# A change to a kernel

A Trainium2 kernel in raw Bass. Each change is traced through the code before it is run; then its result is given, and at the end why.

## The inputs

From the reference program:

~~~python
kernel_name = 'mk_perceiver_d1_seqx_r4_85c551'
~~~

The reference program's inputs, by name, type and shape:

~~~text
x: float32 [64, 32, 256]
ctx_1024: float32 [64, 257, 256]
L0_xattn_Wq: float32 [256, 256]
L0_xattn_bq: float32 [256]
L0_xattn_Wk: float32 [256, 256]
L0_xattn_bk: float32 [256]
L0_xattn_Wv: float32 [256, 256]
L0_xattn_bv: float32 [256]
L0_attn_Wq: float32 [256, 256]
L0_attn_bq: float32 [256]
L0_attn_Wk: float32 [256, 256]
L0_attn_bk: float32 [256]
L0_attn_Wv: float32 [256, 256]
L0_attn_bv: float32 [256]
L0_attn_Wo: float32 [256, 256]
L0_attn_bo: float32 [256]
L0_ffn_gate_W: float32 [256, 8]
L0_ffn_W1: float32 [8, 256, 512]
L0_ffn_b1: float32 [8, 512]
L0_ffn_W2: float32 [8, 512, 256]
L0_ffn_b2: float32 [8, 256]
~~~

## The kernel

This version passes the check below. Parts that the changes do not touch are left out, as marked.

~~~python
from contextlib import ExitStack
import numpy as np
import concourse.bass as bass
from concourse import mybir
ALU = mybir.AluOpType
ACT = mybir.ActivationFunctionType
AX = mybir.AxisListType
F32 = mybir.dt.float32
BF16 = mybir.dt.bfloat16
I32 = mybir.dt.int32
U32 = mybir.dt.uint32
P = 128
B, T, D = 64, 32, 256
S = 257
H, DH = 16, 16
E, HID = 8, 512
N = B * T
GB = P // T
G = N // P
# ... lines 20 to 25 left out
LOOK = 12
RING = 4
TABLE = TILES
SLOTS = E * N + TABLE * P
EARLY = LOOK
# ... lines 31 to 86 left out
    def count(self, before=0):
        return self.i * 2 + (self.c + 1 - before)
    def visits(self):
        return self.i + (self.c // 2 + 1)
    def index(self):
        return self.i * 2 + self.c
class Tile:
    def __init__(self, i, c):
        self.i, self.c, self.pair, self.ring, self.slot = i, c, c % 2, c % RING, c % LOOK
    def index(self):
        return self.i * LOOK + self.c
    def count(self, before=0):
        return self.i * LOOK + (self.c + 1 - before)
# ... lines 100 to 103 left out
    def pair_visits(self, before=0):
# ... lines 105 to 128 left out
def group(n):
    return Group(n // 2, n % 2)
def early(n):
    return Tile(0, n)
# ... lines 133 to 143 left out
def perceiver_layer(nc, x, ctx, consts, slots_init, xWq, xbq, xWk, xbk, xWvT, xbv, WqT, bq, WkT, bk, WvT, bv, WoT, bo,
# ... lines 145 to 147 left out
    with ExitStack() as stack:
# ... lines 149 to 236 left out
        earlier = sb("earlier", [P, P], BF16)
# ... lines 238 to 266 left out
        table = sb("table", [1, 2, TABLE], I32)
        w1 = sb("w1", [P, E, DC, HID])
        w2 = sb("w2", [P, E, HID // P, D])
        b1_cols = sb("b1_cols", [P, E, HID // P])
        w1_now = ctx_in[:, 0].rearrange("p b s d -> p (b s d)").rearrange("p (t c n) -> p t c n", t=2, c=DC)
# ... lines 272 to 283 stand in the diff
        w = TOP * GC * D
        choices = [c.rearrange("p (k g d) -> p k g d", k=TOP, g=GC) for c in (
            unused[:, 0:w], unused[:, w:2 * w], k_heads[:].rearrange("p c h n -> p (c h n)"),
            v_heads[:].rearrange("p b c h w -> p (b c h w)")[:, 0:w])]
        turn = [ps("turn0"), ps("turn1")]
        xa = [ps("xa0"), ps("xa1")]
        pair = ps("sa01", (P, 2, 512))
        sa = [pair[:, 0], pair[:, 1], ps("sa2")]
        att = pair[:, :, 0:D].rearrange("p r (h k) -> p r h k", k=T)
# ... lines 293 to 301 left out
        def turn_bank(t):
            return turn[0] if isinstance(t.i, int) and t.index() < EARLY else turn[t.pair]
        def down_bank(t):
            return turn[1] if isinstance(t.i, int) and t.index() < APART else exp_bank[t.pair]
# ... lines 306 to 312 left out
        names = ("stats1 mv1 eps1 rstd1 xn1 xn1T_ps xn1T_ready x_bv_ready qbk0 qkT_ps qkT_ready "
                 "turned ctxT_ready scores smax_ready ebias_ready probs_ready recip1 probsT_ps probsT_ready "
                 "mix_ps mix_ready mixT_ps mixT_ready xv_ps x1_ready "
                 "stats2 mv2 eps2 rstd2 xn2_ready xn2T_ps xn2T_ready x1_bo_ready k_ps q_ps v_ps qT_ready bvo_ps bo_ready last_ps last_ready "
                 "k_heads_ready v_heads_ready att_ps att_max_ready att_sub_ready att_exp_ready "
                 "att_scale_ready attT_ps attT_ready y_ps y_ready yT_ps yT_ready o_ps x2_ready "
                 "stats3 mv3 eps3 rstd3 xn3_ready x3_ready "
                 "xn3T_ps xn3T_ready logits_ps logit_bias_ready gate_exp_ready "
# ... lines 321 to 327 stand in the diff
        scattered = [sem("scattered0"), sem("scattered1")]
        ids_loaded = [sem(f"ids_loaded{n}") for n in range(LOOK)]
        gathered = [sem(f"gathered{n}") for n in range(RING)]
        scattered_out = [sem("scattered_out0"), sem("scattered_out1")]
        choice_loaded = [sem(f"choice_loaded{n}") for n in range(COMBINE)]
# ... lines 333 to 344 left out
        def _(sp):
            sp.dma_start(raw_wq[:], xWq.rearrange("(c p) d -> p c d", p=P)).then_inc(xw_in, 16)
            sp.dma_start(raw_wk[:], xWk.rearrange("(c p) d -> p c d", p=P)).then_inc(xw_in, 16)
            def load_x(g):
                sp.dma_start(x_in[:, g.p], x[bass.ds(g.index() * P, P)]).then_inc(x_loaded[g.p], 16)
            def load_context(g):
                src = ctx[bass.ds(g.index() * GB, GB)]
# ... lines 352 to 354 left out
            def load_last_rows(g):
                src = ctx[bass.ds(g.index() * GB, GB)]
                sp.dma_start(ctx_last[:, g.p], src[:, S - 1:S].broadcast_to([GB, T, D])).then_inc(last_loaded[g.p], 16)
# ... lines 358 to 369 left out
            with nc.allow_non_contiguous_dma(reason="bias columns"):
# ... lines 371 to 377 left out
            sp.dma_start(xbv_rows[:], xbv.unsqueeze(0).broadcast_to([P, D])).then_inc(rows_in, 16)
            sp.dma_start(bo_rows[:], bo.unsqueeze(0).broadcast_to([P, D])).then_inc(rows_in, 16)
# ... lines 380 to 386 left out
            with nc.allow_non_contiguous_dma(reason="bias columns"):
# ... lines 388 to 391 left out
            def load_routing(a):
# ... lines 393 to 398 left out
                if a.index() in (2, 3):
                    with nc.allow_non_contiguous_dma(reason="bias columns"):
                        for m in range(a.index() % 2 * 2, a.index() % 2 * 2 + 2):
                            sp.dma_start(b1_cols[:, :, m], b1[:, m * P:(m + 1) * P].rearrange("e p -> p e")).then_inc(exp_b_in, 16)
            def store(d):
                sp.wait_ge(s["xn3_ready"], d.count())
                sp.dma_start(normed_rows[bass.ds(d.index() * P, P)], xn3[:, d.p]).then_inc(rows_stored[d.p], 16)
            def load_expert(a):
# ... lines 407 to 409 left out
                if a.p == 1:
                    sp.dma_start(b2_rows[:, e].rearrange("p e n -> p (e n)"), b2[e].broadcast_to([P, D])).then_inc(exp_b_in, 16)
            def slot(a, b, d, c, f):
                following = a is not None and not (isinstance(a.i, int) and a.index() + 2 >= G)
# ... lines 414 to 424 left out
            def load_ids(t, first):
                sp.dma_start(ids[:, t.slot], slots[bass.ds(first, P)]).then_inc(ids_loaded[t.slot], 16)
# ... lines 427 to 436 left out
            for n in range(EARLY, TILES):
                done = early(n - LOOK)
                sp.wait_ge(scattered_out[done.pair], done.pair_visits() * 16)
                load_ids(Tile(n // LOOK, n % LOOK), first_slot(early(n)))
            def load_chunk(q):
                wait_scattered(sp, tiles_until(q))
                wait(sp, s["combined"], q + 1 - CHUNKS)
# ... lines 444 to 446 left out
            def store_chunk(q):
                sp.wait_ge(s["combined"], q + 1)
# ... lines 449 to 455 left out
        def _(pool):
# ... lines 457 to 462 left out
            def rstd_of(g, n):
                pool.wait_ge(s[f"mv{n}"], g.count())
                nc.gpsimd.tensor_tensor(var_eps[:, n - 1], mean_var[:, n - 1, 1:2], eps[:], ALU.add).then_inc(s[f"eps{n}"], 1)
                pool.wait_ge(s[f"eps{n}"], g.count())
                nc.gpsimd.tensor_tensor(rstd[:, n - 1], var_eps[:, n - 1], power[:], ALU.pow).then_inc(s[f"rstd{n}"], 1)
            def residual1(g):
                pool.wait_ge(x_loaded[g.p], g.visits() * 16)
                nc.gpsimd.tensor_tensor(x_bv[:, g.p], x_in[:, g.p], xbv_rows[:], ALU.add).then_inc(s["x_bv_ready"], 1)
# ... lines 471 to 483 left out
            def residual2(a):
# ... lines 485 to 487 left out
                nc.gpsimd.tensor_tensor(x1_bo[:, a.p], x1[:, a.p], bo_rows[:], ALU.add).then_inc(s["x1_bo_ready"], 1)
            def residual3(d):
                pool.wait_ge(s["xn3_ready"], d.count())
                nc.gpsimd.tensor_tensor(x3[:, bass.ds(d.index(), 1)], x2[:, d.p].unsqueeze(1), xn3[:, d.p].unsqueeze(1), ALU.add).then_inc(s["x3_ready"], 1)
# ... lines 492 to 513 left out
            def gather(t):
# ... lines 515 to 521 left out
                if isinstance(t.i, int) and RING <= t.index() < EARLY + RING:
                    pool.wait_ge(s["xgT_ps"], t.count(RING))
                wait_apart(pool, ids_loaded[t.slot], t.slot_visits() * 16, pool_passed)
                nc.gpsimd.indirect_dma_start(
                    out=xg[:, t.ring], out_offset=None, in_=rows,
                    in_offset=bass.IndirectOffsetOnAxis(ap=ids[:, t.slot, 0:1], axis=0)).then_inc(gathered[t.ring], 16)
            def gather_after(t):
                pool.wait_ge(s["xgT_ps"], t.count())
                gather(t.ahead(RING))
            def scatter_out(t):
                wait_apart(pool, s["exp_scaled_ready"], t.count(), pool_passed)
                nc.gpsimd.indirect_dma_start(
                    out=choice_rows, out_offset=bass.IndirectOffsetOnAxis(ap=ids[:, t.slot, 2:3], axis=0),
                    in_=exp_scaled[:, t.pair], in_offset=None).then_inc(scattered_out[t.pair], 16)
# ... lines 536 to 549 left out
        def _(act):
            act.wait_ge(fused, 1)
            nc.scalar.activation(wqk[:], xa[0][:].rearrange("p (c d) -> p c d", c=DC), ACT.Copy, scale=SCALE).then_inc(fused_copied, 1)
# ... lines 553 to 555 left out
            def with_bias(dst, bank, bias, ready, done, g):
                act.wait_ge(s[ready], g.count())
                for c in range(DC):
                    last = nc.scalar.activation(dst[:, c], bank[:, c * P:(c + 1) * P], ACT.Identity, bias=bias[:, c:c + 1])
# ... lines 560 to 563 left out
            def turned_last(g):
# ... lines 565 to 568 left out
                nc.scalar.copy(ctxT[:, g.p, :, :, S - 1],
                               last_keysT[:, :, bass.ds(g.index() * GB, GB)].rearrange("p c b -> p b c")).then_inc(s["ctxT_ready"], 1)
            def flat(ap):
                return ap[:].rearrange("p c t -> p (c t)")
            def norm1T(a):
                copy_out(flat(xn1T), xa[0], D, "xn1T_ps", "xn1T_ready", a)
            def norm2T(b):
                copy_out(flat(xn2T), sa[0], D, "xn2T_ps", "xn2T_ready", b)
            def norm3T(c):
                copy_out(flat(xn3T), gp, D, "xn3T_ps", "xn3T_ready", c)
            def queries(a):
                if isinstance(a.i, int) and a.index() == 0:
                    act.wait_ge(bias_copied, 3)
                with_bias(qkT, xa[1], bqk, "qkT_ps", "qkT_ready", a)
# ... lines 583 to 597 left out
            def cross_exp(a):
                act.wait_ge(s["ebias_ready"], a.count())
                nc.scalar.activation(probs[:], xa[0][:, 0:S], ACT.Exp, bias=ebias[:],
                                     accum_out=ssum[:, 0:1]).then_inc(s["probs_ready"], 1)
            def cross_probsT(a):
                copy_out(flat(probsT), xa[1], D, "probsT_ps", "probsT_ready", a)
            def cross_mixT(a):
                copy_out(flat(mixT), xa[0], D, "mixT_ps", "mixT_ready", a)
            def gates_exp(c):
                act.wait_ge(s["logit_bias_ready"], c.count())
                nc.scalar.activation(gate_exp[:], gp[:, 3 * P:3 * P + E], ACT.Exp, bias=logit_bias[:],
# ... lines 609 to 624 left out
            def slot(a, b, d, c, f):
                if b is None:
                    run((cross_exp, a), (queries, f), (turned0, f), (cross_probsT, a), (turned1, f), (turned_last, f), (cross_mixT, a),
                        (turned2, f), (turned3, f))
                    return
                own = None if isinstance(a.i, int) and a.index() == 1 else a
                run((norm1T, own), (self_weightsT, d), (norm3T, c), (queries, own), (turned0, f), (norm2T, b), (cross_exp, a), (gates_exp, c),
                    (cross_probsT, a), (turned1, f), (self_yT, d), (cross_mixT, a), (turned_last, f), (turned2, f), (turned3, f),
# ... lines 633 to 642 stand in the diff
                    current_w1(after)
                    expert_xT(after)
            def current_w1(t):
                if isinstance(t.i, int) and t.index() == 0:
                    act.wait_ge(w1_in, E * 16)
                    act.wait_ge(s["table_ready"], 1)
                if isinstance(t.i, int) and t.index() == EARLY:
                    act.wait_ge(s["table_ready"], 3)
                e = act.value_load(table[0:1, 0, bass.ds(t.index(), 1)], min_val=0, max_val=E - 1)
                wait(act, s["hid_ps"], t.count(2))
                nc.scalar.copy(w1_now[:, t.pair].unsqueeze(1), w1[:, bass.ds(e, 1)]).then_inc(s["w1_ready"], 1)
            def expert_xT(t):
                if isinstance(t.i, int) and 2 <= t.index() <= EARLY + 1:
                    act.wait_ge(s["hid_ps"], t.count(2))
                act.wait_ge(s["xgT_ps"], t.count())
                nc.scalar.copy(xgT[:, t.pair], turn_bank(t)[:, 0:D].rearrange("p (c t) -> p c t", c=DC)).then_inc(s["xgT_ready"], 1)
            run((norm3T, group(12)), (self_weightsT, group(13)), (norm1T, group(15)), (queries, group(15)), (norm2T, group(14)),
                (gates_exp, group(12)), (cross_exp, group(15)), (cross_probsT, group(15)), (self_yT, group(13)), (cross_mixT, group(15)),
                (current_w1, early(0)), (current_w1, early(1)), (self_exp, group(14)), (expert_xT, early(0)), (expert_xT, early(1)),
                (values, group(14)), (norm2T, group(15)), (self_weightsT, group(14)), (norm3T, group(13)), (expert_xT, early(2)),
# ... lines 663 to 670 stand in the diff
                (current_w1, early(13)), (expert_xT, early(12)), (relu, early(10)), (relu, early(11)), (expert_xT, early(13)))
            tiles(act, step)
            wait_scattered(act, TILES)
            act.wait_ge(s["combined"], COMBINE - CHUNKS)
            load_choice(act, 1, COMBINE - 1)
        @block.vector
        def _(dve):
# ... lines 678 to 690 left out
            def bias_score(g):
                dve.wait_ge(s["xn1"], g.count())
                nc.vector.tensor_tensor_reduce(out=xn1_bk[:], in0=xn1[:, g.p], in1=wqbk_rows[:], scale=1.0, scalar=0.0,
                                               op0=ALU.mult, op1=ALU.add, accum_out=qbk[:, g.p, 0:1]).then_inc(s["qbk0"], 1)
            def bias_score_end(g):
                dve.wait_ge(s["qbk0"], g.count())
                nc.vector.tensor_tensor(qbk[:, g.p, 1:2], qbk[:, g.p, 0:1], bqbk[:], ALU.add)
# ... lines 698 to 711 left out
            def constant_tables(a):
# ... lines 713 to 715 left out
                nc.vector.tensor_copy(v_heads[:, :, :, :, DH].rearrange("p b c h -> p (b c) h"),
                                      vhead_mask.unsqueeze(1).broadcast_to([P, GB * H // HQ, HQ])).then_inc(s["tables_set"], 1)
                nc.vector.tensor_copy(k_ropes[:], k_rope.unsqueeze(2).broadcast_to([P, HQ, GB, T])).then_inc(s["tables_set"], 1)
                dve.wait_ge(s["tables_set"], 3)
            def gate_sum_of(c):
                dve.wait_ge(s["gate_exp_ready"], c.count())
                nc.vector.reciprocal(gate_sum[:, 1:2], gate_sum[:, 0:1]).then_inc(s["gate_recip"], 1)
            def gates_of(c):
                dve.wait_ge(s["gate_recip"], c.count())
                nc.vector.tensor_scalar(gates[:], gate_exp[:], gate_sum[:, 1:2], None, ALU.mult).then_inc(s["gates_ready"], 1)
            def largest_gates(c):
                wait_apart(dve, s["gates_ready"], c.count(), dve_passed)
                nc.vector.max(top_gates[:], gates[:]).then_inc(s["top_gates_ready"], 1)
            def largest_experts(c):
                wait_apart(dve, s["top_gates_ready"], c.count(), dve_passed)
                nc.vector.max_index(top_experts[:], top_gates[:], gates[:]).then_inc(s["top_index"], 1)
                nc.vector.tensor_scalar(top_sum[:, 0:1], top_gates[:, 0:1], top_gates[:, 1:2], 1e-8, ALU.add, ALU.add).then_inc(s["top_sum_ready"], 1)
            def weights_sum(c):
# ... lines 734 to 737 left out
            def chosen_rows(c):
# ... lines 739 to 742 left out
            def routed_rows(c):
                dve.wait_ge(s["chosen_ready"], c.count() * TOP)
                nc.vector.tensor_tensor(routed[:], chosen[:, 0], chosen[:, 1], ALU.add).then_inc(s["routed_ready"], 1)
            def slot_rows(c):
# ... lines 747 to 749 left out
                nc.vector.tensor_copy(slot_row[:, c.p, :, 0:3:2].unsqueeze(1), tokens[:, bass.ds(c.index(), 1)]).then_inc(s["row_ready"], 1)
            def routed_sum(c):
                dve.wait_ge(s["routed_ready"], c.count())
                nc.vector.tensor_tensor(routed_before[:, 1 - c.p], routed_before[:, c.p], routed[:], ALU.add).then_inc(s["routed_sum"], 1)
            def gate_places(c):
# ... lines 755 to 758 left out
                if isinstance(c.i, int) and c.index() == EARLY_GROUPS - 1:
                    nc.vector.tensor_scalar(counts[:], gp[0:1, 3 * P + 2 * E:3 * P + 3 * E], 1.0 - P, None, ALU.add).then_inc(s["table_step"], 1)
                nc.vector.tensor_tensor(places[:], gp[:, 3 * P + E:3 * P + 2 * E], cst[:, C_FIRST:C_FIRST + E], ALU.add).then_inc(s["places_ready"], 1)
            def own_places(c):
# ... lines 763 to 765 left out
                for k in range(TOP):
                    nc.vector.tensor_tensor_reduce(out=own_place[:, k], in0=chosen[:, k], in1=places[:], scale=1.0, scalar=0.0,
                                                   op0=ALU.mult, op1=ALU.add, accum_out=place[:, k:k + 1]).then_inc(s["place_ready"], 1)
            def own_slots(c):
                dve.wait_ge(s["place_ready"], c.count() * TOP)
                nc.vector.tensor_copy(place_slot[:, c.p], place[:]).then_inc(s["place_slot_ready"], 1)
            def queries_of(b):
# ... lines 773 to 781 left out
                if isinstance(b.i, int) and b.index() == 0:
                    dve.wait_ge(s["bvo_ps"], 1)
                    dve.wait_ge(rows_in, 48)
                    nc.vector.tensor_tensor(bo_rows[:], gp[:, 0:D], bo_rows[:], ALU.add).then_inc(s["bo_ready"], 1)
            def keys_of(b, k):
                dve.wait_ge(s["k_ps"], b.count())
                nc.vector.scalar_tensor_tensor(
                    out=k_heads[:, k], in0=sa[0][:, D + k * P:D + (k + 1) * P].unsqueeze(1).broadcast_to([P, HQ, P]),
                    scalar=b_cols[:, 1, k:k + 1], in1=k_ropes[:].rearrange("p h b t -> p h (b t)"),
                    op0=ALU.add, op1=ALU.mult).then_inc(s["k_heads_ready"], 1)
            def cross_largest(a):
                dve.wait_ge(s["scores"], a.count())
                nc.vector.tensor_reduce(smax[:], xa[0][:, 0:S], AX.X, ALU.max, negate=True).then_inc(s["smax_ready"], 1)
            def cross_bias(a):
                dve.wait_ge(s["smax_ready"], a.count())
                nc.vector.tensor_scalar(ebias[:], smax[:], qbk[:, a.p, 1:2], qbk[:, a.p, 1:2], ALU.subtract, ALU.add).then_inc(s["ebias_ready"], 1)
# ... lines 798 to 800 left out
            def less_largest(b):
# ... lines 802 to 805 left out
            def logits_largest(c):
# ... lines 807 to 811 left out
            def cross_mix(a):
                dve.wait_ge(last_loaded[a.p], a.visits() * 16)
                dve.wait_ge(s["mix_ps"], a.count())
                nc.vector.scalar_tensor_tensor(out=mix[:], in0=ctx_last[:, a.p], scalar=probs[:, S - 1:S],
                                               in1=xa[0][:, 0:D], op0=ALU.mult, op1=ALU.add).then_inc(s["mix_ready"], 1)
            def cross_end(a):
# ... lines 818 to 820 left out
                nc.vector.scalar_tensor_tensor(out=x1[:, a.p], in0=xa[1][:, 0:D], scalar=ssum[:, 1:2], in1=x_bv[:, a.p],
                                               op0=ALU.mult, op1=ALU.add).then_inc(s["x1_ready"], 1)
# ... lines 823 to 829 left out
            def self_scaled(d):
                heads = sa[2][:, 0:H * (DH + 1)].rearrange("p (h w) -> p h w", w=DH + 1)
                dve.wait_ge(s["att_scale_ready"], d.count())
                nc.vector.tensor_tensor(as_heads(y[:], H, DH), heads[:, :, 0:DH],
                                        att_scale[:].unsqueeze(2).broadcast_to([P, H, DH]), ALU.mult).then_inc(s["y_ready"], 1)
            def self_end(d):
# ... lines 836 to 839 left out
                nc.vector.tensor_tensor(x2[:, d.p], sa[2][:, 0:D], x1_bo[:, d.p], ALU.add).then_inc(s["x2_ready"], 1)
            def norm3(d):
# ... lines 842 to 845 left out
            def normed3(d):
# ... lines 847 to 849 left out
            def keys_first(b):
# ... lines 851 to 857 left out
            def mean3(d):
# ... lines 859 to 872 left out
            def tiles_of_experts(done):
# ... lines 874 to 878 left out
                nc.vector.tensor_reduce(tile_count[:], started[:], AX.X, ALU.add).then_inc(s["table_step"], 1)
# ... lines 880 to 882 left out
                nc.vector.tensor_scalar(row_skip[:], tile_count[:], -float(P), float(N), ALU.mult, ALU.add).then_inc(s["table_step"], 1)
                dve.wait_ge(s["table_step"], done + 4)
                nc.vector.tensor_reduce(tile_end[:], up_to[:], AX.X, ALU.add).then_inc(s["table_step"], 1)
                dve.wait_ge(s["table_step"], done + 6)
                return done + 6
            def tiles_passed(done):
                n = EARLY
                nc.vector.tensor_tensor(passed[:, 0:n, 0:E], tile_number[:, 0:n].unsqueeze(2).broadcast_to([1, n, E]),
                                        tile_end[:].unsqueeze(1).broadcast_to([1, n, E]), ALU.is_ge).then_inc(s["table_step"], 1)
                dve.wait_ge(s["table_step"], done + 1)
                nc.vector.tensor_tensor(passed_rows[:, 0:n, 0:E], passed[:, 0:n, 0:E], row_skip[:].unsqueeze(1).broadcast_to([1, n, E]),
                                        ALU.mult).then_inc(s["table_step"], 1)
                nc.vector.tensor_reduce(tile_expert[:, 0:n], passed[:, 0:n, 0:E], AX.X, ALU.add).then_inc(s["table_step"], 1)
                dve.wait_ge(s["table_step"], done + 2)
                nc.vector.tensor_reduce(tile_row[:, 0:n], passed_rows[:, 0:n, 0:E], AX.X, ALU.add).then_inc(s["table_step"], 1)
                dve.wait_ge(s["table_step"], done + 4)
                return done + 4
            def early_table():
                done = tiles_passed(tiles_of_experts(1))
                nc.vector.tensor_scalar(table[:, 0, 0:EARLY], tile_expert[:, 0:EARLY], float(E - 1), None, ALU.min)
                nc.vector.scalar_tensor_tensor(out=table[:, 1, 0:EARLY], in0=tile_number[:, 0:EARLY], scalar=float(P), in1=tile_row[:, 0:EARLY],
                                               op0=ALU.mult, op1=ALU.add).then_inc(s["table_ready"], 1)
                nc.vector.tensor_scalar(early_count[:], tile_end[:], float(EARLY), None, ALU.min).then_inc(s["table_step"], 1)
# ... lines 906 to 908 left out
                nc.vector.tensor_scalar(tile_start[:], tile_number, early_count[:, 0:1], float(P), ALU.add, ALU.mult).then_inc(s["table_step"], 1)
            EARLY_STEPS = 14
            def late_stages():
# ... lines 912 to 914 left out
                nc.vector.tensor_tensor(begun[:], so_far[:].unsqueeze(2).broadcast_to([1, STAGES, N // P]),
                                        cst[0:1, C_FULL:C_FULL + N // P].unsqueeze(1).broadcast_to([1, STAGES, N // P]),
                                        ALU.is_gt).then_inc(s["table_step"], 1)
                dve.wait_ge(s["table_step"], done + 3)
                nc.vector.tensor_reduce(until[:, E:E + STAGES], begun[:], AX.X, ALU.add).then_inc(s["table_step"], 1)
# ... lines 920 to 922 left out
                nc.vector.tensor_tensor(stage_up_to[:], stage_tiles[:].rearrange("p (s e) -> p s e", e=E).unsqueeze(2).broadcast_to([1, len(CUTS), E, E]),
                                        cst[0:1, C_UP_TO:C_UP_TO + E * E].rearrange("p (a b) -> p a b", a=E).unsqueeze(1).broadcast_to([1, len(CUTS), E, E]),
                                        ALU.mult).then_inc(s["table_step"], 1)
                dve.wait_ge(s["table_step"], done + 6)
                nc.vector.tensor_reduce(stage_end[:].rearrange("p (s e) -> p s e", e=E), stage_up_to[:], AX.X, ALU.add).then_inc(s["table_step"], 1)
                dve.wait_ge(s["table_step"], done + 7)
                for n in range(E, STAGES, E):
                    nc.vector.tensor_scalar(stage_end[:, n:n + E], stage_end[:, n:n + E], stage_end[:, n - 1:n], None, ALU.add).then_inc(s["table_step"], 1)
                    dve.wait_ge(s["table_step"], done + 7 + n // E)
                nc.vector.tensor_tensor(stage_gap[:], until[:, E:E + STAGES], stage_end[:], ALU.subtract).then_inc(s["table_step"], 1)
                nc.vector.tensor_scalar(stage_start[:, STAGES:STAGES + 1], stage_end[:, STAGES - 1:STAGES], -float(P), float(E * N), ALU.mult, ALU.add).then_inc(s["table_step"], 1)
                dve.wait_ge(s["table_step"], done + 10)
                nc.vector.scalar_tensor_tensor(out=stage_start[:, 0:STAGES].rearrange("p (s e) -> p s e", e=E),
                                               in0=stage_gap[:].rearrange("p (s e) -> p s e", e=E), scalar=float(P),
                                               in1=first.unsqueeze(1).broadcast_to([1, len(CUTS), E]), op0=ALU.mult, op1=ALU.add).then_inc(s["table_step"], 1)
# ... lines 938 to 940 left out
            def late_table():
# ... lines 942 to 944 left out
                nc.vector.tensor_tensor(passed[:], tile_number.unsqueeze(2).broadcast_to([1, LATE, STAGES]),
                                        stage_end[:].unsqueeze(1).broadcast_to([1, LATE, STAGES]), ALU.is_ge).then_inc(s["table_step"], 1)
                dve.wait_ge(s["table_step"], done + 1)
                nc.vector.tensor_tensor(passed_rows[:], passed[:], stage_skip[:].unsqueeze(1).broadcast_to([1, LATE, STAGES]),
                                        ALU.mult).then_inc(s["table_step"], 1)
                dve.wait_ge(s["table_step"], done + 2)
                nc.vector.tensor_reduce(tile_row[:], passed_rows[:], AX.X, ALU.add).then_inc(s["table_step"], 1)
                dve.wait_ge(s["table_step"], done + 3)
                nc.vector.tensor_tensor(table[:, 1, EARLY:TABLE], tile_start[:], tile_row[:], ALU.add).then_inc(s["table_ready"], 1)
                nc.vector.tensor_tensor(late_row[:], tile_start[:], tile_row[:], ALU.add).then_inc(s["table_step"], 1)
                dve.wait_ge(s["table_step"], done + 4)
                nc.vector.tensor_tensor(past[:], late_row[:].unsqueeze(2).broadcast_to([1, LATE, E - 1]),
                                        first[:, 1:E].unsqueeze(1).broadcast_to([1, LATE, E - 1]), ALU.is_ge).then_inc(s["table_step"], 1)
                dve.wait_ge(s["table_step"], done + 5)
                nc.vector.tensor_reduce(tile_expert[:], past[:], AX.X, ALU.add).then_inc(s["table_step"], 1)
                dve.wait_ge(s["table_step"], done + 6)
# ... lines 961 to 979 stand in the diff
                        combine(q)
            def combine(q):
                if q == 0:
                    dve.wait_ge(s["x3_ready"], G)
                part = slice(q * GC, (q + 1) * GC)
                both = choices[q % CHUNKS]
                dve.wait_ge(choice_loaded[q], 16 * TOP)
                nc.vector.tensor_tensor(both[:, 0], both[:, 0], both[:, 1], ALU.add).then_inc(s["first_added"], 1)
                dve.wait_ge(s["first_added"], q + 1)
                nc.vector.tensor_tensor(x3[:, part], x3[:, part], both[:, 0], ALU.add).then_inc(s["combined"], 1)
            def expert_out(t):
                e = expert_of(t)
                dve.wait_ge(s["exp_ps"], t.count())
                nc.vector.tensor_tensor(exp_out[:, t.pair].unsqueeze(1), down_bank(t)[:, 0:D].unsqueeze(1), b2_rows[:, bass.ds(e, 1)], ALU.add).then_inc(s["exp_out_ready"], 1)
                dve.wait_ge(s["exp_out_ready"], t.count())
                wait(dve, scattered_out[t.pair], t.pair_visits(1) * 16)
                nc.vector.tensor_scalar(exp_scaled[:, t.pair], exp_out[:, t.pair], ids[:, t.slot, 1:2].bitcast(F32), None, ALU.mult).then_inc(s["exp_scaled_ready"], 1)
# ... lines 997 to 999 left out
            def last_stages(g):
                late_stages()
            def last_table(g):
                late_table()
                dve.wait_ge(s["table_ready"], 3)
            run((first_table, group(15)), (logits_largest, group(12)), (cross_largest, group(15)), (cross_bias, group(15)),
                (keys_second, group(14)), (self_sums, group(13)), (gate_sum_of, group(12)), (self_scaled, group(13)), (gates_of, group(12)),
                (queries_of, group(14)), (keys_first, group(14)), (cross_mix, group(15)), (largest_gates, group(12)), (cross_sum, group(15)),
# ... lines 1008 to 1032 stand in the diff
            mm = nc.tensor.matmul
            def transposes(bank, src, n=DC):
                for c in range(n):
                    last = nc.tensor.transpose(bank[:, c * P:(c + 1) * P], src[:, c * P:(c + 1) * P], ident)
                return last
            def keep_busy(n):
# ... lines 1039 to 1043 left out
            for m in range(DC):
                for k in range(DC):
                    last = mm(xa[0][:, m * D:(m + 1) * D], raw_wq[:, k, m * P:(m + 1) * P], raw_wk[:, k], start=(k == 0), stop=(k == DC - 1))
# ... lines 1047 to 1059 left out
            for k in range(DC):
                bk_all = raw_b[:, 1, k:k + 1].broadcast_to([P, P])
                mm(gp[:, 0:D], bk_all, raw_wq[:, k], start=(k == 0), stop=(k == DC - 1))
            for k in range(DC):
                bk_all = raw_b[:, 1, k:k + 1].broadcast_to([P, P])
# ... lines 1065 to 1077 left out
            def norm1T(a):
                pe.wait_ge(s["xn1"], a.count())
                transposes(xa[0], xn1[:, a.p]).then_inc(s["xn1T_ps"], 1)
            def queries(a):
# ... lines 1082 to 1084 left out
                project(xa[1], 0, wqk, xn1T).then_inc(s["qkT_ps"], 1)
# ... lines 1086 to 1101 left out
            def norm3T(c):
# ... lines 1103 to 1140 left out
            def ranks(c):
                wait(pe, s["routed_sum"], c.count(1))
# ... lines 1143 to 1161 left out
            def cross_probsT(a):
# ... lines 1163 to 1165 left out
                transposes(xa[1], probs[:], SK).then_inc(s["probsT_ps"], 1)
# ... lines 1167 to 1174 left out
            def cross_mixT(a):
                pe.wait_ge(s["mix_ready"], a.count())
                transposes(xa[0], mix[:]).then_inc(s["mixT_ps"], 1)
            def cross_out(a):
# ... lines 1179 to 1181 left out
                for k in range(DC):
                    last = mm(xa[1][:, 0:D], mixT[:, k], w_xv[:, k], start=(k == 0), stop=(k == DC - 1))
                last.then_inc(s["xv_ps"], 1)
            def self_scores(b):
# ... lines 1186 to 1189 left out
                for r in range(2):
                    mm(sa[r][:, 0:D], query_rows[:], causal_low[:].unsqueeze(1).broadcast_to([P, H // 2, T]), start=True, stop=False)
# ... lines 1192 to 1228 left out
            def slot(a, b, d, c, f):
                if b is None:
# ... lines 1231 to 1234 left out
                run((norm1T, own), (self_weightsT, d), (norm3T, c), (queries, own), (self_mix, d), (turn0, f), (cross_scores, a), (norm2T, b),
# ... lines 1236 to 1238 left out
            def expert_of(t):
                return pe.value_load(table[0:1, 0, bass.ds(t.index(), 1)], min_val=0, max_val=E - 1)
            def turn_rows(t):
                if isinstance(t.i, int) and 0 < t.index() <= EARLY:
                    pe.wait_ge(s["xgT_ready"], t.index())
                if isinstance(t.i, int) and t.index() == EARLY + 1:
                    pe.wait_ge(s["exp_out_ready"], APART)
                pe.wait_ge(gathered[t.ring], t.ring_visits() * 16)
                transposes(turn_bank(t), xg[:, t.ring]).then_inc(s["xgT_ps"], 1)
            def up_half(t, half):
                for m in range(half * 2, half * 2 + 2):
                    for k in range(DC):
                        last = mm(xa[t.pair][:, m * P:(m + 1) * P], w1_now[:, t.pair, k, m * P:(m + 1) * P], xgT[:, t.pair, k],
                                  start=(k == 0), stop=(k == DC - 1))
                return last
            def up_first(t):
# ... lines 1255 to 1261 stand in the diff
            def up_rest(t):
                up_half(t, 1).then_inc(s["hid_ps"], 1)
            def up(t):
                pe.wait_ge(s["w1_ready"], t.count())
                pe.wait_ge(s["xgT_ready"], t.count())
                up_half(t, 0)
                up_rest(t)
            def down_half(t, half):
                e = expert_of(t)
                for k in range(half * 2, half * 2 + 2):
                    last = mm(down_bank(t)[:, 0:D].unsqueeze(1), hid_relu[:, t.pair, k], w2[:, bass.ds(e, 1), k], start=(k == 0), stop=(k == HID // P - 1))
                return last
            def down_first(t):
# ... lines 1275 to 1277 left out
                elif t.index() < APART:
                    pe.wait_ge(s["exp_out_ready"], t.count(1))
# ... lines 1280 to 1282 left out
                elif t.index() >= APART + 2:
                    pe.wait_ge(s["exp_out_ready"], t.count(2))
                pe.wait_ge(s["hid_ready"], t.count())
                down_half(t, 0)
            def down_rest(t):
                down_half(t, 1).then_inc(s["exp_ps"], 1)
            def step(t, following, after, ahead):
                if following is not None:
                    up(following)
# ... lines 1292 to 1297 stand in the diff
                last.then_inc(s["exp_ps"], 1)
            run((norm1T, group(15)), (norm3T, group(12)), (self_weightsT, group(13)), (queries, group(15)), (self_mix, group(13)),
                (norm2T, group(14)), (cross_scores, group(15)), (logits_rows, group(12)), (self_keys, group(14)), (self_queries, group(14)),
                (cross_probsT, group(15)), (self_yT, group(13)), (cross_mix, group(15)), (self_scores, group(14)), (cross_mixT, group(15)),
                (self_out, group(13)), (cross_out, group(15)), (self_values, group(14)), (turn_rows, early(0)), (self_weightsT, group(14)),
                (ranks, group(12)), (up_first, early(0)), (turn_rows, early(1)), (up_rest, early(0)), (norm2T, group(15)),
                (up_first, early(1)), (turn_rows, early(2)), (up_rest, early(1)), (norm3T, group(13)), (self_keys, group(15)),
# ... lines 1305 to 1308 left out
                (turn_rows, early(5)), (norm3T, group(14)), (up_rest, early(4)), (logits_rows, group(14)), (self_mix, group(15)),
                (turn_rows, early(6)), (down_first, early(2)), (up_first, early(5)), (self_yT, group(15)), (down_rest, early(2)),
                (self_out, group(15)), (up_rest, early(5)), (down_first, early(3)), (up_first, early(6)), (ranks, group(14)),
                (down_rest, early(3)), (turn_rows, early(7)), (norm3T, group(15)), (up_rest, early(6)), (logits_rows, group(15)),
# ... lines 1313 to 1344 left out
~~~

## The check

Each version is built for the chip and then run in the instruction-level simulator with its race detector on. The run must end, and the outputs must be finite and agree with the reference within bounds. A version can fail by a data race, a semaphore race, a deadlock, NaN or inf, wrong values, a read of memory that it has not written, or a refusal by the build. The simulator fills memory that was never written with NaN and refuses most reads of bytes that still belong to an earlier tile.

## Change 1, to the kernel above

~~~diff
--- before.py
+++ after.py
@@ -272,12 +272,11 @@
         b2_rows = sb("b2_rows", [P, E, D])
         ids = sb("ids", [P, LOOK, 3], I32)
         reused = ctxT[:].rearrange("p g b c s -> p (g b c s)")
-        widths = (RING * D, 2 * D, 2 * D, 2 * HID, 2 * HID)
-        xg, xgT, exp_out, hid, hid_relu = (reused[:, sum(widths[:n]):sum(widths[:n + 1])] for n in range(len(widths)))
+        widths = (RING * D, 2 * D, 2 * D, 2 * HID)
+        xg, xgT, exp_out, hid_relu = (reused[:, sum(widths[:n]):sum(widths[:n + 1])] for n in range(len(widths)))
         xg = xg.rearrange("p (t d) -> p t d", t=RING)
         xgT = xgT.rearrange("p (t c n) -> p t c n", t=2, c=DC)
         exp_out = exp_out.rearrange("p (t d) -> p t d", t=2)
-        hid = hid.rearrange("p (t c n) -> p t c n", t=2, c=HID // P)
         hid_relu = hid_relu.rearrange("p (t c n) -> p t c n", t=2, c=HID // P)
         exp_scaled = sb("exp_scaled", [P, 2, D])
         unused = ctx_in[:, 1].rearrange("p b s d -> p (b s d)")
@@ -321,7 +320,7 @@
                  "gate_recip gates_ready top_gates_ready top_index top_expert_ready chosen_ready routed_ready tables_set "
                  "routed_sum rank_ps places_ready place_ready place_slot_ready top_sum_ready top_recip row_ready "
                  "table_step table_ready "
-                 "xgT_ps xgT_ready w1_ready hid_ps hid_biased hid_ready exp_ps exp_out_ready exp_scaled_ready first_added combined")
+                 "xgT_ps xgT_ready w1_ready hid_ps hid_ready exp_ps exp_out_ready exp_scaled_ready first_added combined")
         rows_stored = [sem("rows_stored0"), sem("rows_stored1")]
         spare_ready, gate_in, w1_in, w2_in, exp_b_in, tri_ready = (
             sem(n) for n in ("spare_ready", "gate_in", "w1_in", "w2_in", "exp_b_in", "tri_ready"))
@@ -633,10 +632,16 @@
                     (self_exp, b), (values, b))
             pipeline(act, slot)
             def relu(t):
+                if isinstance(t.i, int) and t.index() == 0:
+                    act.wait_ge(exp_b_in, (E + HID // P) * 16)
+                e = act.value_load(table[0:1, 0, bass.ds(t.index(), 1)], min_val=0, max_val=E - 1)
                 if isinstance(t.i, int) and 2 <= t.index() < EARLY:
                     act.wait_ge(s["exp_ps"], t.count(2))
-                act.wait_ge(s["hid_biased"], t.count())
-                nc.scalar.activation(hid_relu[:, t.pair], hid[:, t.pair], ACT.Relu).then_inc(s["hid_ready"], 1)
+                act.wait_ge(s["hid_ps"], t.count())
+                for m in range(HID // P):
+                    last = nc.scalar.activation(hid_relu[:, t.pair, m], xa[t.pair][:, m * P:(m + 1) * P], ACT.Relu,
+                                                bias=b1_cols[:, bass.ds(e, 1), m])
+                last.then_inc(s["hid_ready"], 1)
             def step(t, following, after, ahead):
                 relu(t)
                 if after is not None:
@@ -663,8 +668,8 @@
                 (relu, early(0)), (current_w1, early(2)), (gates_exp, group(13)), (self_yT, group(14)), (expert_xT, early(3)),
                 (relu, early(1)), (current_w1, early(3)), (current_w1, early(4)), (self_exp, group(15)), (values, group(15)),
                 (self_weightsT, group(15)), (expert_xT, early(4)), (relu, early(2)), (norm3T, group(14)), (expert_xT, early(5)),
-                (current_w1, early(5)), (gates_exp, group(14)), (expert_xT, early(6)), (current_w1, early(6)), (self_yT, group(15)),
-                (relu, early(3)), (relu, early(4)), (current_w1, early(7)), (expert_xT, early(7)), (norm3T, group(15)),
+                (current_w1, early(5)), (gates_exp, group(14)), (expert_xT, early(6)), (relu, early(3)), (current_w1, early(6)), (self_yT, group(15)),
+                (relu, early(4)), (current_w1, early(7)), (expert_xT, early(7)), (norm3T, group(15)),
                 (gates_exp, group(15)), (relu, early(5)), (current_w1, early(8)), (expert_xT, early(8)), (expert_xT, early(9)),
                 (relu, early(6)), (current_w1, early(9)), (expert_xT, early(10)), (relu, early(7)), (current_w1, early(10)),
                 (expert_xT, early(11)), (current_w1, early(11)), (relu, early(8)), (current_w1, early(12)), (relu, early(9)),
@@ -961,19 +966,8 @@
                 nc.vector.tensor_copy(table[:, 0, EARLY:TABLE], tile_expert[:]).then_inc(s["table_ready"], 1)
             def expert_of(t):
                 return dve.value_load(table[0:1, 0, bass.ds(t.index(), 1)], min_val=0, max_val=E - 1)
-            def hidden(t):
-                if isinstance(t.i, int) and t.index() == 0:
-                    dve.wait_ge(exp_b_in, (E + HID // P) * 16)
-                e = expert_of(t)
-                if isinstance(t.i, int) and 2 <= t.index() <= EARLY:
-                    dve.wait_ge(s["hid_ready"], t.count(2))
-                dve.wait_ge(s["hid_ps"], t.count())
-                nc.vector.tensor_tensor(hid[:, t.pair].unsqueeze(1), xa[t.pair][:].rearrange("p (e c n) -> p e c n", e=1, c=HID // P),
-                                        b1_cols[:, bass.ds(e, 1)].unsqueeze(3).broadcast_to([P, 1, HID // P, P]), ALU.add).then_inc(s["hid_biased"], 1)
             sums = {33: (0,), 34: (1,), 35: (2, 3), 36: (4,), 37: (5,), 38: (6, 7)}
             def step(t, following, after, ahead):
-                if following is not None:
-                    hidden(following)
                 expert_out(t)
                 if isinstance(t.i, int):
                     for q in sums.get(t.index(), ()):
@@ -1008,25 +1002,22 @@
                 (largest_experts, group(12)), (self_largest, group(14)), (less_largest, group(14)), (weights_sum, group(12)),
                 (cross_end, group(15)), (self_end, group(13)), (chosen_rows, group(12)), (norm2, group(15)), (routed_rows, group(12)),
                 (mean2, group(15)), (slot_rows, group(12)), (routed_sum, group(12)), (norm3, group(13)), (normed2, group(15)),
-                (mean3, group(13)), (gate_places, group(12)), (normed3, group(13)), (hidden, early(0)), (keys_first, group(15)),
+                (mean3, group(13)), (gate_places, group(12)), (normed3, group(13)), (keys_first, group(15)),
                 (logits_largest, group(13)), (keys_second, group(15)), (self_sums, group(14)), (gate_sum_of, group(13)),
                 (own_places, group(12)), (own_slots, group(12)), (queries_of, group(15)), (self_scaled, group(14)), (gates_of, group(13)),
-                (expert_out, early(0)), (largest_gates, group(13)), (hidden, early(1)), (self_largest, group(15)), (self_end, group(14)),
-                (less_largest, group(15)), (largest_experts, group(13)), (norm3, group(14)), (mean3, group(14)), (hidden, early(2)),
-                (weights_sum, group(13)), (normed3, group(14)), (chosen_rows, group(13)), (routed_rows, group(13)), (gate_places, group(13)),
-                (hidden, early(3)), (expert_out, early(1)), (logits_largest, group(14)), (own_places, group(13)), (self_sums, group(15)),
-                (slot_rows, group(13)), (gate_sum_of, group(14)), (self_scaled, group(15)), (hidden, early(4)), (gates_of, group(14)),
+                (expert_out, early(0)), (largest_gates, group(13)), (self_largest, group(15)), (self_end, group(14)),
+                (less_largest, group(15)), (largest_experts, group(13)), (norm3, group(14)), (mean3, group(14)),                 (weights_sum, group(13)), (normed3, group(14)), (chosen_rows, group(13)), (routed_rows, group(13)), (gate_places, group(13)),
+                (expert_out, early(1)), (logits_largest, group(14)), (own_places, group(13)), (self_sums, group(15)),
+                (slot_rows, group(13)), (gate_sum_of, group(14)), (self_scaled, group(15)), (gates_of, group(14)),
                 (routed_sum, group(13)), (largest_gates, group(14)), (largest_experts, group(14)), (weights_sum, group(14)),
                 (expert_out, early(2)), (own_slots, group(13)), (self_end, group(15)), (norm3, group(15)), (chosen_rows, group(14)),
-                (mean3, group(15)), (slot_rows, group(14)), (routed_rows, group(14)), (hidden, early(5)), (normed3, group(15)),
+                (mean3, group(15)), (slot_rows, group(14)), (routed_rows, group(14)), (normed3, group(15)),
                 (gate_places, group(14)), (routed_sum, group(14)), (expert_out, early(3)), (own_places, group(14)),
-                (logits_largest, group(15)), (hidden, early(6)), (gate_sum_of, group(15)), (gates_of, group(15)), (own_slots, group(14)),
+                (logits_largest, group(15)), (gate_sum_of, group(15)), (gates_of, group(15)), (own_slots, group(14)),
                 (largest_gates, group(15)), (largest_experts, group(15)), (weights_sum, group(15)), (chosen_rows, group(15)),
                 (slot_rows, group(15)), (routed_rows, group(15)), (expert_out, early(4)), (gate_places, group(15)), (own_places, group(15)),
-                (own_slots, group(15)), (hidden, early(7)), (last_stages, group(15)), (expert_out, early(5)), (last_table, group(15)), (hidden, early(8)),
-                (hidden, early(9)), (expert_out, early(6)), (hidden, early(10)), (routed_sum, group(15)), (expert_out, early(7)),
-                (hidden, early(11)), (expert_out, early(8)), (expert_out, early(9)), (expert_out, early(10)), (hidden, early(12)),
-                (expert_out, early(11)))
+                (own_slots, group(15)), (last_stages, group(15)), (expert_out, early(5)), (last_table, group(15)),                 (expert_out, early(6)), (routed_sum, group(15)), (expert_out, early(7)),
+                (expert_out, early(8)), (expert_out, early(9)), (expert_out, early(10)),                 (expert_out, early(11)))
             tiles(dve, step)
         @block.tensor
         def _(pe):
@@ -1255,7 +1246,7 @@
                 if t.index() < 2:
                     pe.wait_ge(s["mixT_ready"] if t.index() == 0 else s["x1_ready"], G)
                 else:
-                    pe.wait_ge(s["hid_biased"], t.count(2))
+                    pe.wait_ge(s["hid_ready"], t.count(2))
                 pe.wait_ge(s["w1_ready"], t.count())
                 pe.wait_ge(s["xgT_ready"], t.count())
                 up_half(t, 0)
@@ -1292,6 +1283,7 @@
                 if after is not None:
                     turn_rows(after)
                 e = expert_of(t)
+                pe.wait_ge(s["exp_out_ready"], t.count(2))
                 pe.wait_ge(s["hid_ready"], t.count())
                 for k in range(HID // P):
                     last = mm(down_bank(t)[:, 0:D].unsqueeze(1), hid_relu[:, t.pair, k], w2[:, bass.ds(e, 1), k], start=(k == 0), stop=(k == HID // P - 1))
~~~

### Trace

1. The hunks, in order.
 - Views over `ctxT`: `hid` goes. `hid_relu` moves from elements 3072..4095 to 2048..3071.
 - Semaphores: `hid_biased` goes.
 - ACT `relu`: it waits `exp_b_in` at tile 0, loads `e`, waits `hid_ps`, and issues four activations from `xa[t.pair]` with bias `b1_cols[:, bass.ds(e, 1), m]`.
 - ACT list: `relu` of early(3) moves ahead of `current_w1` of early(6) and `self_yT` of group 15.
 - DVE: `hidden` goes, from the function, the step and the list.
 - PE `up_first`: waits `hid_ready` at `t.count(2)` in place of `hid_biased`.
 - PE `step`: a new wait on `exp_out_ready` at `t.count(2)`.

2. The moved view. The widths are 4*256, 512, 512 and 1024, so `hid_relu` covers 2048..3071, the bytes that `hid` had. One group of `ctxT` has 2*4*257 = 2056 elements, so the view overlaps eight elements of buffer 0 and part of buffer 1. Can relu(0) overwrite keys that cross_scores(15) still reads? Relu(0) waits `hid_ps` at 1. PE issues cross_scores(15) long before `up_rest` of early(0), and the Trainium skill's TensorE page says matmuls start and end in program order. The first writer therefore comes after the last PE reader. Both 512-element halves of `hid_relu` are fully written by m = 0..3 before `down` reads them.

3. Operands of the activation. The input is [128, 128] fp32 in PSUM and the output [128, 128] in SBUF. The bias slices [P, 8, 4] with a one-wide dynamic range and an integer, giving [P, 1]. `with_bias` already uses a [P, 1] bias on a PSUM bank, and the skill describes such per-partition pointers. The new part is the register-held address of the bias. The printed code uses dynamic slices as tensor operands (`w1[:, bass.ds(e, 1)]`, `b2_rows[:, bass.ds(e, 1)]`), but every printed pointer scalar has a Python index. The Trainium skill does not say whether a pointer scalar may be register-addressed. This remains a build risk with no printed line against it.

4. The arithmetic. Column block m of the bank holds hidden rows m*128 to m*128+127 on partitions. `b1_cols[:, :, m]` is loaded from `b1[:, m * P:(m + 1) * P]` with p on partitions. Relu(in + bias) equals the old add followed by Relu.

5. Loads and the table. `exp_b_in` reaches (8 + 4)*16 = 192 from eight `b2` and four `b1` loads. ACT waits 192 before the first bias read. DVE lost that wait: can expert_out(0) read `b2_rows` too soon? It first waits `exp_ps` at 1, which follows down(0), which waits `hid_ready` at 1, which follows the ACT wait. The chain covers `b2_rows`. For `table`, ACT passes `table_ready` 1 in current_w1(0), listed before relu(0), and `table_ready` 3 in current_w1(12), before relu(12). DVE's own `expert_of` in `expert_out` stands after `first_table` in DVE's list; `hidden` held no wait on the table.

6. Only the last of four activations increments. The skill calls the ScalarE queue strict FIFO, and an increment attached to the fourth fires at its completion, after the others. PE therefore sees all four blocks.

7. Bank `xa`. Up(t) overwrites the bank that relu(t-2) reads. In early tiles, `up_first(5)` waits `hid_ready` 4, which is relu(3). Tiles 0 and 1 keep the waits on `mixT_ready` and `x1_ready`. In the loop, step 20 issues up(21) into `xa[1]`; relu(19) was its last reader, and step 19 on PE waited `hid_ready` 20 before its down. Those accesses are ordered, so no bank conflict arises there.

8. `hid_relu` against the matmuls that read it. Early tiles 2..11 wait `exp_ps` at `t.count(2)`. In the loop, relu(20) has only `hid_ps` 21. PE issued up(20) in step 19, after down(18) in step 18, so in-order matmul completion covers buffer 0. The boundary is tile 12: relu(12) does not meet `t.index() < EARLY`. It is safe if PE issues `up_rest` of early(12) after down(10). The PE list there is left out. In the loop the steady pattern puts up(t+1) after down(t-1), and DVE's old list had `hidden` of 12 after `expert_out` of 10.

9. The down bank. Formerly expert_out(t-2) preceded hidden(t) on DVE, which preceded relu(t), which preceded down(t). With `hidden` gone that chain breaks. Is anything left to hold down(14) off the bank expert_out(12) reads? The new wait gives `exp_out_ready` 13 at t = 14, that is expert_out(12). For t = 12 the value is 11, expert_out(10). The added line closes the write after read.

10. Deadlock among the early lists, since `up_first` now depends on ACT order.
 - up_first(5) needs relu(3). Ahead of it ACT has expert_xT(6), needing turn_rows(6) and up(4), and gates_exp(14), needing logits_rows(14). PE issues all of them before up_first(5). Relu(3) needs `exp_ps` 2, down(1), which precedes down_first(2).
 - In the old ACT order, self_yT(15) stood ahead of relu(3), while PE's self_yT(15) follows up_first(5). That would be a cycle; the move of relu(3) removes it.
 - up_first(6) needs relu(4): self_yT(15), up(4) and down(2) all precede it on PE. DVE's y for group 15 does not wait on this.
 - up_first(8) needs relu(6), behind expert_xT(9) on ACT, so turn_rows(9) and up(7) must precede it on PE. up_first(9) and up_first(10) need turn_rows(10) and turn_rows(11) likewise. up_first(4) needs down(0) and self_values(15) earlier. Those PE lines are left out. Printed turns do run ahead at times: turn_rows(6) stands before up_first(5). No printed pair forms a cycle.

11. The loop's waits. PE step t: up(t+1) needs ACT step t-1; turn(t+2) follows; down(t) needs relu(t), which needs up(t) from step t-1 on PE; `exp_out_ready` needs down(t-2) and earlier scatters. Every edge points backwards, so no cycle appears.

12. Other losses with `hidden`. Its wait on `hid_ready` protected `hid`, which no longer exists. `current_w1` keeps `hid_ps` at `t.count(2)`; `xgT` keeps its waits. No printed line still names `hid` or `hid_biased`.

13. Weighing. No certain fault follows from the printed lines. The dependence broken by dropping `hidden` is replaced at the down bank, and one list cycle is visibly avoided. The riskiest new access is relu's read of `xa` against the next up, closed by `pe.wait_ge(s["hid_ready"], t.count(2))`. What remains is the register-addressed bias (a refusal) and the unseen PE order around tiles 8 to 12 (a deadlock or, at tile 12, a race). The forecast is a pass, with moderate confidence.

Verdict before the run: it passes the check (chance of passing: 64 in 100).

### Result

The version passed the check. It also gave the right result on a Trainium2 chip.

## Why change 1 passed

A near version failed with a data race:

~~~text
PsumBankConflict: PSUM bank conflict (core 0): PE WRITE(sa2) and the earlier DVE READ(sa2) both use PSUM bank 6, partitions 0-31, and nothing orders them: the earlier instruction is DVE instruction #802 and engine PE is only synchronized with DVE instructions through #800.
Prior Instruction I-5488 : DVE TensorTensor out=[dt.float32@ctxT_set+1536:[[4112, 128], [1, 256]]] in=[dt.float32@sa2_set:[[512, 128], [1, 256]], dt.float32@b2_rows_set:R[DVE_tmp_5493][[2048, 128], [1, 256]]] op=AluOpType.add  update:S[exp_out_ready]++1
[cut]
~~~

From that version to this one:

~~~diff
--- before.py
+++ after.py
@@ -1284,4 +1284,5 @@
                     turn_rows(after)
                 e = expert_of(t)
+                pe.wait_ge(s["exp_out_ready"], t.count(2))
                 pe.wait_ge(s["hid_ready"], t.count())
                 for k in range(HID // P):
~~~

Dropping `hidden` removed a step from a cross-engine chain. Before, DVE read the down bank in `expert_out(t-2)`, then ran `hidden(t)` in its own later step. ACT's relu waited `hid_biased`, and PE's down waited `hid_ready`. So `hid_ready` implied that the bank had been read. Now relu follows `hid_ps` directly, DVE is out of that path, and `hid_ready` no longer implies that DVE has read the bank.

The added `pe.wait_ge(s["exp_out_ready"], t.count(2))` restores the order: at t = 14 it asks for 13, the increment of `expert_out(12)`, which read the same bank.

The near version lacks only that line in `step`. Its message names a PE write to `sa2` against DVE instruction #802, the `expert_out` add. That add writes `ctxT_set+1536`, the start of `exp_out` (1024 + 512), so an even tile, and updates `exp_out_ready`; PE was synchronized only through #800. The message does not give the tile. The rule is from the message, and the Trainium skill's PSUM page agrees: two engines on one bank and quadrant must be ordered, since the hardware does not arbitrate.

For `xa`, `up_first` now waits `hid_ready`, and in `step` the previous down's wait covers it. Moving relu(3) ahead of `self_yT` of group 15 avoids a cycle with `up_first` of early(5). That older order with the new wait was not run.

The trace in hindsight. The forecast was right. Step 9 decided it: it found that removing `hidden` cut the chain to the down bank and closed it with the new `exp_out_ready` wait, recounted as 13 at t = 14 and 11 at t = 12. The near version's message confirms that hazard. 

Step 3's doubt about a register-addressed bias is settled by the build and by the right result on the chip. Steps 8 and 10 left the PE order around early tiles 8 to 12 to left-out lines; the pass shows that no deadlock or reported race arises there.

To carry over. When an engine's stage is removed from a pipeline, check which PSUM reads by that engine were ordered only because the stage followed them in its queue, and look for a wait, direct or through a chain of other engines, that covers them before each reuse of those banks.
